# A change to a kernel

A Trainium2 kernel in raw Bass. Each change is traced through the code before it is run; then its result is given, and at the end why.

## The kernel

This version passes the check below. Parts that the changes do not touch are left out, as marked.

~~~python
from contextlib import ExitStack
import numpy as np
import concourse.bass as bass
from concourse import mybir
from concourse.alu_op_type import AluOpType as ALU
F32 = mybir.dt.float32
BF16 = mybir.dt.bfloat16
F32R = mybir.dt.float32r
ACT = mybir.ActivationFunctionType
AX_X = mybir.AxisListType.X
P = 128
S = 4096
D = 256
HEADS = 16
HD = D // HEADS
QUADS = 4
JH = HEADS // QUADS
CW = 512
CHUNKS = S // CW
TILES = CW // P
HALF = D // P
PARTS = 2
Q_PART = (0, 1, 0)
# ... lines 24 to 26 left out
KROWS = len(Q_PART) * HD
RT = 64
RTILES = P // RT
# ... lines 30 to 35 stand in the diff
SPREADS = 16 * RTILES * TILES
VW = HD + 1
EXPERTS = 8
HID = 1024
HK = HID // P
K_HALVES = (slice(0, HK // 2), slice(HK // 2, HK))
NEG = -3.0e38
EPS = 1e-5
FREE = 1
TASKS = [(g, c) for g in range(QUADS) for c in range(CHUNKS)]
# ... lines 46 to 48 left out
LAST_OF_QUAD = [LAST[CHUNKS * (g + 1) - 1] for g in range(QUADS)]
UNITS = [(n, t, kc, b) for n, (g, c) in enumerate(TASKS) for kc in range(c + 1) for t in range(TILES)
         for b in range(JP)]
# ... lines 52 to 54 left out
KRING = 14
QRING = 6
PROBS = 4
# ... lines 58 to 70 left out
def plan():
    pe_order, act_order, dve_order, sp_order = [], [], [], []
    pe = act = dve = 0.0
    mode = "pair"
    free = {b: 0.0 for b in BANKS}
    reader = {b: None for b in BANKS}
    exp_end, pv_end, rows, main_end = {}, {}, {}, {}
# ... lines 78 to 133 left out
        after = read_by(banks) if banks else None
# ... lines 135 to 212 left out
def build(nc, x, wqk, wvT, woT, lnsb, attnT, attnb, w1, b1, w2, b2, nextT, nextb, cvec, wmod,
          rope, ident, halves, later, ownrows, out):
    parts = nc.dram_tensor("parts_scratch", [PARTS, 2, HD // 2, 2 * JH, QUADS, S], F32, kind="Internal").ap()
    with ExitStack() as whole:
        def sem(name):
            return whole.enter_context(nc.semaphore(name))
        def keep(name, shape, dt=F32):
            return whole.enter_context(nc.sbuf_tensor(name, shape, dt))
# ... lines 221 to 228 left out
        project(nc, sem, bank, whole, dict(
            x=x, wqk=wqk, wvT=wvT, woT=woT, cvec=cvec, wmod=wmod, rope=rope, ident=ident, parts=parts,
            id_f=id_f, mod_bc=mod_bc, mod_col=mod_col, wo_g=wo_g, att_o=att_o, halves=halves, later=later,
            ownrows=ownrows))
# ... lines 233 to 235 left out
def begin(engine, *semaphores):
    for s in semaphores:
        engine.sem_inc(s, FREE)
def alone(engine, passed):
    engine.sem_inc(passed, 1)
# ... lines 241 to 247 left out
def project_block(nc, sem, bank, ctx, a, v_all):
    def sb(name, shape, dt=F32):
        return ctx.enter_context(nc.sbuf_tensor(name, shape, dt))
# ... lines 251 to 263 left out
    xs = sb("xs", [P, 2, TILES, D])
    stats = sb("stats", [P, 2, TILES, 6])
# ... lines 266 to 271 stand in the diff
    qk = sb("qk", [P, 2, 2, CW])
    rot = sb("rot", [P, 2, 2, 2, CW])
    rest = sb("rest", [P, 2, 2, 2, CW])
    pp = [sb(f"p{n + 1}", [P, 2, 2, CW], F32R) for n in range(PARTS)]
    passed_dve, passed_pool, passed_sp = sem("passed_dve"), sem("passed_pool"), sem("passed_sp")
# ... lines 277 to 279 left out
    mod_ps, mod_ev, gate_st, wo_rdy, const_p = sem("mod_ps"), sem("mod_ev"), sem("gate_st"), sem("wo_rdy"), sem("const_p")
    x_in = [sem("x_in0"), sem("x_in1")]
# ... lines 282 to 287 stand in the diff
    cos_done, sin_done, rot_done = sem("cos_done"), sem("sin_done"), sem("rot_done")
    p1_done, p2_done = sem("p1_done"), sem("p2_done")
# ... lines 290 to 292 left out
    def slots(engine, slot):
# ... lines 294 to 297 left out
        for c in range(5, CHUNKS + 1):
            slot(0, c)
    with nc.Block() as block:
        @block.sync
        def _(sp):
            begin(sp, *stored)
            def load_x(i, off):
                if off >= 2:
                    sp.wait_ge(xn_done, TILES * (i * 2 + off - 1))
                    alone(sp, passed_sp)
                sp.dma_start(xs[:, off % 2, :, :],
# ... lines 309 to 317 left out
            def store(i, off, n):
                done = (p1_done, p2_done)[n]
                sp.wait_ge(done, (FREE if n == 1 else 0) + 2 * (i * 2 + off) + 2)
                alone(sp, passed_sp)
                for z in range(2):
                    rows = slice(z * P // 2, (z + 1) * P // 2)
                    for eo in range(2):
                        sp.dma_start(a["parts"][n, eo, :, :, 2 * z:2 * z + 2, bass.ds((i * 2 + off) * CW, CW)]
                                     .rearrange("d h b s -> (d h) b s"),
                                     pp[n][rows, eo, :, :].bitcast(F32)).then_inc(stored[n], 16)
# ... lines 328 to 339 left out
            def slot(i, off):
# ... lines 341 to 344 left out
                if off + 3 < CHUNKS:
# ... lines 346 to 350 left out
            for n in range(PARTS):
                sp.wait_ge(stored[n], FREE + 16 * STORES * CHUNKS)
        @block.gpsimd
        def _(pool):
# ... lines 355 to 357 left out
            def inverse_std(i, off):
                pool.wait_ge(mv_done, TILES * (i * 2 + off + 1))
                if off >= 2:
                    pool.wait_ge(xn_done, TILES * (i * 2 + off - 1))
# ... lines 362 to 370 stand in the diff
                if off:
                    pool.wait_ge(rot_done, 2 * (i * 2 + off - 1))
                for eo in range(2):
                    pool.wait_ge(qk_ev, 2 * (i * 2 + off) + eo + 1)
                    nc.gpsimd.tensor_tensor(rest[:, par, eo, :, :], qk[:, eo, :, :],
                                            cs[:, par, 1:2, :].broadcast_to([P, 2, CW]), ALU.mult)\
                        .then_inc(sin_done, 1)
            def slot(i, off):
                if off < CHUNKS:
                    by_sin(i, off)
                if off + 2 < CHUNKS:
# ... lines 382 to 387 left out
        def _(dve):
            begin(dve, p2_done)
            def moments(i, off):
                par = off % 2
                dve.wait_ge(x_in[par], 16 * (i + off // 2 + 1))
                for t in range(TILES):
# ... lines 394 to 409 stand in the diff
                if off:
                    dve.wait_ge(p2_done, FREE + 2 * (i * 2 + off - 1))
                for eo in range(2):
                    dve.wait_ge(qk_ev, 2 * (i * 2 + off) + eo + 1)
                    nc.vector.tensor_tensor(rot[:, par, eo, :, :], qk[:, eo, :, :],
                                            cs[:, par, 0:1, :].broadcast_to([P, 2, CW]), ALU.mult)\
                        .then_inc(cos_done, 1)
            def rotate(i, off):
                par = off % 2
                dve.wait_ge(sin_done, 2 * (i * 2 + off) + 2)
                dve.wait_ge(cos_done, 2 * (i * 2 + off) + 2)
                for eo in range(2):
                    nc.vector.tensor_tensor(rot[:, par, eo, :, :], rot[:, par, eo, :, :], rest[:, par, 1 - eo, :, :],
                                            ALU.subtract if eo == 0 else ALU.add).then_inc(rot_done, 1)
            def cut(i, off):
                par = off % 2
                dve.wait_ge(rot_done, 2 * (i * 2 + off) + 2)
                dve.wait_ge(stored[1], FREE + 16 * STORES * (i * 2 + off))
                for eo in range(2):
                    dve.wait_ge(p1_done, 2 * (i * 2 + off) + eo + 1)
                    nc.vector.tensor_tensor(pp[1][:, eo, :, :], rot[:, par, eo, :, :], pp[0][:, eo, :, :].bitcast(F32),
                                            ALU.subtract).then_inc(p2_done, 1)
            def modulation():
# ... lines 433 to 441 left out
                for n, k in enumerate((2, 5)):
                    gate = a["mod_bc"][:, k * D:(k + 1) * D]
                    nc.vector.tensor_scalar(gate_s[:, n, :], gate, 0.0, 2.0, ALU.is_ge, ALU.mult).then_inc(gate_st, 1)
                    nc.vector.scalar_tensor_tensor(out=gate_m[:, n, :], in0=gate, scalar=-1.0, in1=gate,
                                                   op0=ALU.mult, op1=ALU.max).then_inc(gate_st, 1)
# ... lines 447 to 450 left out
                for n, k in enumerate((2, 5)):
                    nc.vector.scalar_tensor_tensor(out=a["mod_bc"][:, k * D:(k + 1) * D], in0=gate_s[:, n, :],
                                                   scalar=-1.0, in1=gate_m[:, n, :], op0=ALU.add, op1=ALU.mult)\
                        .then_inc(gate_st, 1)
                dve.wait_ge(gate_st, 8)
                for h in range(HALF):
                    nc.vector.tensor_tensor(a["wo_g"][:, h, :], w_o[:, h, :], a["mod_bc"][:, 2 * D:3 * D], ALU.mult)\
# ... lines 458 to 461 left out
            dve.wait_ge(silu_s, 1)
            nc.vector.reciprocal(c_exp[:, :], c_inv[:, :]).then_inc(silu_s, 1)
# ... lines 464 to 470 stand in the diff
                                        None, ALU.add).then_inc(mod_ev, 1)
            dve.wait_ge(silu_s, 3)
            dve.wait_ge(ones_set, 1)
            for h in range(HALF):
                nc.vector.tensor_scalar(c_wide[:, h, :], ones[:, :], c_silu[:, h:h + 1], None, ALU.mult)\
                    .then_inc(silu_s, 1)
# ... lines 477 to 484 stand in the diff
                    moments(i, off + 2)
                if off:
# ... lines 487 to 490 left out
            modulation()
        @block.scalar
# ... lines 493 to 498 stand in the diff
                    act.wait_ge(v_ps, TILES * (i * 2 + off - 1))
                for h in range(HALF):
                    act.wait_ge(hT_ps, HALF * (i * 2 + off) + h + 1)
                    nc.scalar.activation(hT[:, off % 2, h, :], bank(T_BANKS[h]), ACT.Identity,
                                         bias=a["mod_col"][:, h:h + 1], scale=a["mod_col"][:, 2 + h:3 + h])\
# ... lines 504 to 512 left out
            def take_v(i, off):
                for t in range(TILES):
                    act.wait_ge(v_ps, TILES * (i * 2 + off) + t - t % 2 + 2)
                    nc.scalar.activation(
                        v_all[:, :, bass.ds((i * 2 + off) * TILES + t, 1), :, 0:HD]
                        .rearrange("p g o j d -> p g (o j) d"),
                        bank(V_BANKS[t // 2])[:, (t % 2) * D:(t % 2 + 1) * D]
                        .rearrange("p (g j d) -> p g j d", g=QUADS, j=JH), ACT.Copy).then_inc(v_ev, 1)
            def part1(i, off):
                act.wait_ge(stored[0], FREE + 16 * STORES * (i * 2 + off))
                act.wait_ge(p2_done, FREE + 2 * (i * 2 + off))
                for eo in range(2):
# ... lines 525 to 530 stand in the diff
                    take_qk(i, off)
                if off + 1 < CHUNKS:
                    modulate(i, off + 1)
                if off < CHUNKS:
# ... lines 535 to 538 left out
        def _(pe):
# ... lines 540 to 548 left out
            def turn(i, off):
                pe.wait_ge(xn_done, TILES * (i * 2 + off + 1))
                if off:
                    pe.wait_ge(hT_ev, HALF * (i * 2 + off))
                for h in range(HALF):
# ... lines 554 to 556 left out
                    mm.then_inc(hT_ps, 1)
# ... lines 558 to 591 left out
            pe.wait_ge(hT_ev, HALF * CHUNKS)
# ... lines 593 to 597 left out
            pe.wait_ge(qk_ev, 2 * CHUNKS)
            mod_columns(((2, 3), (3, 4)))
def attend_block(nc, sem, bank, ctx, a, v_all):
    def sb(name, shape, dt=F32):
        return ctx.enter_context(nc.sbuf_tensor(name, shape, dt))
    k_aug = sb("k_aug", [P, JP, KRING, CW], F32R)
    q_aug = sb("q_aug", [P, QRING, JP, CW], F32R)
    prob = sb("prob", [P, PROBS, JH, CW])
    o_sb = sb("o_sb", [P, 2, CW])
    id_h = sb("id_h", [P, RTILES, P], F32R)
    later_h = sb("later_h", [P, RTILES, P], F32R)
    mx = sb("mx", [P, QRING, RTILES, JP, TILES, CHUNKS])
# ... lines 610 to 618 stand in the diff
    score_done, most_done, turn_done, norm_done, pv_done = (sem("score_done"), sem("most_done"), sem("turn_done"),
                                                            sem("norm_done"), sem("pv_done"))
    act_read, dve_read = sem("act_read"), sem("dve_read")
    masks_cut = sem("masks_cut")
    nm_done, cut_done, linv_done = sem("nm_done"), sem("cut_done"), sem("linv_done")
# ... lines 624 to 630 stand in the diff
            def load_parts(to, heads, runs, g, c, done):
                rows = a["parts"][:, :, :, heads, g:g + 1, c * CW:(c + 1) * CW]\
                    .rearrange("n e d (b r) o s -> r (n e d) (b o) s", r=RTILES)
                for r in range(RTILES):
                    for block, part, blocks in runs:
                        first = r * RT + block * HD
                        sp.dma_start(to[first:first + blocks * HD].bitcast(F32), rows[r, part * HD:(part + blocks) * HD])\
                            .then_inc(done, 16)
            def load_keys(k):
# ... lines 640 to 645 stand in the diff
                load_parts(q_aug[:, n % QRING, :, :], slice(0, JH), Q_RUNS, *TASKS[n], q_in[n % QRING])
            def spread(n):
                sp.wait_ge(act_read, ACT_AT["turn", n, None])
                for r in range(RTILES):
                    rows = slice(r * RT + KROWS, r * RT + ROWS)
                    for t in range(TILES):
                        first = (t * RTILES + r) * MCOLS
# ... lines 653 to 669 stand in the diff
            for kind, n in SP_ORDER:
                if kind == "queries":
                    load_queries(n)
                elif kind == "keys":
                    load_keys(n)
# ... lines 675 to 681 stand in the diff
        @block.tensor
        def _(pe):
# ... lines 684 to 689 left out
            def scores(s, b, banks, after):
# ... lines 691 to 696 left out
                keys = k_aug[:, b, key_slot(n, kb // TILES)[0], kb % TILES * P:(kb % TILES + 1) * P]
                for r in range(RTILES):
                    rows = slice(r * RT, r * RT + ROWS)
                    mm = nc.tensor.matmul(bank(banks[r])[:, q0:CW], keys[rows], q_aug[rows, n % QRING, b, q0:CW],
# ... lines 701 to 711 left out
            def most(i, banks, after):
                n, t, kc, b = UNITS[i]
                width = unit_width(i)
                if t == 0 and b == 0:
                    slot, loaded = key_slot(n, kc)
                    pe.wait_ge(k_in[slot], loaded)
# ... lines 718 to 720 left out
                for r in range(RTILES):
                    rows = slice(r * RT, r * RT + KROWS)
# ... lines 723 to 746 left out
            def values(s):
# ... lines 748 to 753 left out
                for j in range(JH):
                    mm = nc.tensor.matmul(pv[32 * j:32 * j + VW, q0:CW], v_all[:, g, kb, j, :],
                                          prob[:, s % PROBS, j, q0:CW], start=(kb == 0), stop=(s == LAST[n]),
# ... lines 757 to 759 left out
            pe.wait_ge(pad_set, 1)
            pe.wait_ge(pv_zero, 1)
            for kind, i, b, banks, after in PE_ORDER:
# ... lines 763 to 770 stand in the diff
                elif kind == "turn":
                    turn(i, banks, after)
# ... lines 773 to 775 left out
        def _(act):
            def exponent(s, j, from_bank):
                q0 = CW - step_width(s)
# ... lines 779 to 781 left out
                nc.scalar.activation(prob[:, s % PROBS, j, q0:CW], bank(from_bank)[:, q0:CW], ACT.Exp,
                                     scale=float(HD) ** -0.5).then_inc(act_read, 1)
# ... lines 784 to 794 left out
            act.wait_ge(pv_zero, 1)
# ... lines 796 to 803 left out
        def _(dve):
            def most(i, r, from_bank):
                n, t, kc, b = UNITS[i]
                dve.wait_ge(most_done, RTILES * i + r + 1)
                nc.vector.tensor_reduce(mx[:, n % QRING, r, b, t, kc:kc + 1], bank(from_bank)[:, 0:unit_width(i)], AX_X,
                                        ALU.max).then_inc(dve_read, 1)
            def negate(n):
                c = TASKS[n][1]
                dve.wait_ge(dve_read, DVE_AT["most", LAST_UNIT[n], RTILES - 1])
# ... lines 813 to 815 left out
            def norm(n, from_bank):
# ... lines 817 to 821 left out
                nc.vector.tensor_tensor(
# ... lines 823 to 825 left out
                    ALU.mult).then_inc(dve_read, 1)
            nc.vector.memset(pv, 0.0).then_inc(pv_zero, 1)
# ... lines 828 to 835 left out
        def _(pool):
            nc.gpsimd.memset(nm_p[:, :, :].bitcast(F32), 0.0).then_inc(pad_set, 1)
            pool.wait_ge(pad_set, 1)
            pool.wait_ge(masks_in, 32)
# ... lines 840 to 843 left out
            def cut(n):
# ... lines 845 to 849 left out
                nc.gpsimd.tensor_tensor(lo, nm[:, n % QRING, :, :, :], hi.bitcast(F32), ALU.subtract).then_inc(cut_done, 1)
            for n in range(len(TASKS)):
                cut(n)
def feed(nc, sem, bank, a):
    with ExitStack() as ctx:
        x1 = ctx.enter_context(nc.sbuf_tensor("x1", [P, S // P, D], F32))
        xaT = a["att_o"][:, :, :].rearrange("p (c h t) d -> p c h (t d)", c=CHUNKS, h=HALF)
        def weights(name, shape, dt=F32):
            return ctx.enter_context(nc.sbuf_tensor(name, shape, dt))
# ... lines 859 to 863 left out
        with ExitStack() as mine:
            mix_block(nc, sem, bank, mine, a, x1, xaT, e)
        with ExitStack() as mine:
            expert_block(nc, sem, bank, mine, a, x1, xaT, e)
def mix_block(nc, sem, bank, ctx, a, x1, xaT, e):
    def sb(name, shape, dt=F32):
        return ctx.enter_context(nc.sbuf_tensor(name, shape, dt))
# ... lines 871 to 874 left out
    xs = sb("xs2", [P, 2, TILES, D])
    oc = sb("oc", [P, 2, TILES, D])
    oT = sb("oT", [P, 2, HALF, CW])
    stats = sb("stats2", [P, 2, 2, TILES, 6])
# ... lines 879 to 884 stand in the diff
    x3T = sb("x3T", [P, HALF, CW])
    passed_dve, passed_pool, passed_sp = sem("m_passed_dve"), sem("m_passed_pool"), sem("m_passed_sp")
    w_in, x_in, o_in = sem("m_w_in"), [sem("m_x_in0"), sem("m_x_in1")], [sem("m_o_in0"), sem("m_o_in1")]
    half_set = sem("m_half_set")
# ... lines 889 to 894 stand in the diff
    O_BANKS, H_BANKS, X3_BANKS, WO_BANKS = (0, 1), (2, 3), (4, 5), (6, 7)
    SLOTS = CHUNKS + 2
    def there(i, off):
        return not isinstance(i, int) or 0 <= off < CHUNKS
# ... lines 899 to 906 left out
    with nc.Block() as block:
        @block.sync
        def _(sp):
            def load_o(i, off):
                if off >= 2:
                    sp.wait_ge(oT_ps, HALF * (i * 2 + off - 1))
                    alone(sp, passed_sp)
                sp.dma_start(oc[:, off % 2, :, :], a["att_o"][:, bass.ds((i * 2 + off) * TILES, TILES), :])\
                    .then_inc(o_in[off % 2], 16)
            def load_x(i, off):
                if off >= 2:
                    sp.wait_ge(x1_done, FREE + 2 * (i * 2 + off - 1))
# ... lines 919 to 935 left out
            for par in range(2):
                sp.wait_ge(o_in[par], 16 * CHUNKS // 2)
                sp.wait_ge(x_in[par], 16 * CHUNKS // 2)
        @block.tensor
        def _(pe):
# ... lines 941 to 947 left out
            def turn_o(i, off):
# ... lines 949 to 951 left out
                if off >= 3:
                    pe.wait_ge(xa_done, FREE + HALF * (i * 2 + off - 3))
                turn(i, off, O_BANKS, oc[:, off % 2], oT_ps)
            def slot(i, off):
                if there(i, off):
                    pe.wait_ge(oT_ev, HALF * (i * 2 + off + 1))
                    pe.wait_ge(x1_done, FREE + 2 * (i * 2 + off))
# ... lines 959 to 966 left out
                if there(*back):
                    pe.wait_ge(xn_done[1], FREE + TILES * (i * 2 + off - 1))
                    pe.wait_ge(x3T_ev, FREE + HALF * (i * 2 + off - 2))
                    turn(*back, X3_BANKS, xn[:, 1, off % 2], x3_ps)
                if there(i, off + 1):
                    turn_o(i, off + 1)
                if there(i, off - 1):
# ... lines 974 to 976 left out
                    turn(i, off - 1, H_BANKS, h2[:, (off - 1) % 2], h2_ps)
                if there(*back):
                    pe.wait_ge(w_in, 48)
                    pe.wait_ge(x3T_ev, FREE + HALF * (i * 2 + off - 1))
                    if there(i, off + 1):
                        pe.wait_ge(oT_ev, HALF * (i * 2 + off + 2))
                    for m in range(HALF):
                        if not there(i, off + 1):
                            pe.wait_ge(xa_done, FREE + HALF * (off - 3) + m + 1)
# ... lines 986 to 988 left out
                        mm.then_inc(at_ps, 1)
            turn_o(0, 0)
# ... lines 991 to 997 stand in the diff
                for h in range(HALF):
                    act.wait_ge(oT_ps, HALF * (i * 2 + off) + h + 1)
                    nc.scalar.activation(oT[:, off % 2, h, :], bank(O_BANKS[h]), ACT.Copy).then_inc(oT_ev, 1)
            def slot(i, off):
                if there(i, off - 2):
                    act.wait_ge(at_ps, FREE + HALF * (i * 2 + off - 2))
                    for h in range(HALF):
                        act.wait_ge(x3_ps, FREE + HALF * (i * 2 + off - 2) + h + 1)
                        nc.scalar.activation(x3T[:, h, :], bank(X3_BANKS[h]), ACT.Identity,
                                             bias=ln_col[:, HALF + h:HALF + h + 1], scale=ln_col[:, h:h + 1])\
                            .then_inc(x3T_ev, 1)
                if there(i, off + 1):
                    take_o(i, off + 1)
                if there(i, off - 1):
                    if off >= 2:
                        act.wait_ge(xa_done, FREE + HALF * (i * 2 + off - 2))
                    for h in range(HALF):
# ... lines 1015 to 1020 stand in the diff
                        nc.scalar.activation(e["w1_p"][0][:, h, :], e["w1_s"][:, h, :], ACT.Copy).then_inc(e["w1_hi"], 1)
                if off == SLOTS - 3:
# ... lines 1023 to 1025 left out
                            .then_inc(e["w2_hi"], 1)
            take_o(0, 0)
            act.wait_ge(w_in, 48)
# ... lines 1029 to 1035 stand in the diff
                for t in range(TILES):
# ... lines 1037 to 1050 stand in the diff
                    dve.wait_ge(x_in[par], 16 * (i + off // 2 + 1))
                    for b in range(2):
                        dve.wait_ge(wo_ps, 2 * (i * 2 + off) + b + 1)
                        nc.vector.tensor_tensor(
                            x1[:, bass.ds((i * 2 + off) * TILES + 2 * b, 2), :],
                            bank(WO_BANKS[b]).rearrange("p (t d) -> p t d", t=2),
                            xs[:, par, 2 * b:2 * b + 2, :], ALU.add).then_inc(x1_done, 1)
                    dve.wait_ge(x1_done, FREE + 2 * (i * 2 + off) + 2)
                    alone(dve, passed_dve)
                    tile = lambda t: x1[:, bass.ds((i * 2 + off) * TILES + t, 1), :].rearrange("p o d -> p (o d)")
                    moments(0, i, off, tile)
# ... lines 1062 to 1075 stand in the diff
                        dve.wait_ge(at_ps, FREE + HALF * (i * 2 + off - 2) + m + 1)
                        nc.vector.scalar_tensor_tensor(
                            out=xaT[:, bass.ds(i * 2 + off - 2, 1), m, :].rearrange("p o s -> p (o s)"), in0=bank(O_BANKS[m]),
                            scalar=ab_col[:, m:m + 1], in1=h2T[:, par, m, :], op0=ALU.add, op1=ALU.add)\
                            .then_inc(xa_done, 1)
            slots(dve, slot)
        @block.gpsimd
        def _(pool):
            nc.gpsimd.memset(half_neg[:, :], -0.5).then_inc(half_set, 1)
            pool.wait_ge(half_set, 1)
            def inverse_std(k, i, off):
                par = off % 2
                pool.wait_ge(mv_done[k], TILES * (i * 2 + off + 1))
                if off >= 2 or (k == 1 and off >= 1):
                    pool.wait_ge(xn_done[k], (FREE if k else 0) + TILES * (i * 2 + off - 1))
# ... lines 1091 to 1099 stand in the diff
                    inverse_std(0, i, off)
                if there(i, off - 1):
                    inverse_std(1, i, off - 1)
                if there(i, off):
                    pool.wait_ge(xn_done[0], TILES * (i * 2 + off + 1))
                    if off >= 2:
                        pool.wait_ge(h2_ps, HALF * (i * 2 + off - 1))
                        pool.wait_ge(xn_done[1], FREE + TILES * (i * 2 + off - 1))
                    nc.gpsimd.tensor_tensor(
                        h2[:, par, :, :], xn[:, 0, par, :, :],
                        a["mod_bc"][:, 4 * D:5 * D].unsqueeze(1).broadcast_to([P, TILES, D]), ALU.mult).then_inc(scaled, 1)
                    pool.wait_ge(scaled, i * 2 + off + 1)
                    nc.gpsimd.tensor_tensor(
                        h2[:, par, :, :], h2[:, par, :, :],
                        a["mod_bc"][:, 3 * D:4 * D].unsqueeze(1).broadcast_to([P, TILES, D]), ALU.add).then_inc(h2_done, 1)
            slots(pool, slot)
            for h in range(HALF):
                pool.wait_ge(e["w1_hi"], h + 1)
                nc.gpsimd.tensor_tensor(e["w1_p"][1][:, h, :], e["w1_s"][:, h, :], e["w1_p"][0][:, h, :].bitcast(F32),
                                        ALU.subtract).then_inc(e["w1_lo"], 1)
            for n, ks in enumerate(K_HALVES):
                pool.wait_ge(e["w2_hi"], n + 1)
                nc.gpsimd.tensor_tensor(e["w2_p"][1][:, ks, :], e["w2_s"][:, ks, :], e["w2_p"][0][:, ks, :].bitcast(F32),
                                        ALU.subtract).then_inc(e["w2_lo"], 1)
def expert_block(nc, sem, bank, ctx, a, x1, xaT, early):
    def sb(name, shape, dt=F32):
        return ctx.enter_context(nc.sbuf_tensor(name, shape, dt))
# ... lines 1127 to 1143 left out
    passed_sp, passed_pool, passed_dve = sem("e_passed_sp"), sem("e_passed_pool"), sem("e_passed_dve")
# ... lines 1145 to 1164 left out
    with nc.Block() as block:
        @block.sync
        def _(sp):
# ... lines 1168 to 1192 left out
            def slot(i, off):
# ... lines 1194 to 1196 left out
                if off:
                    e = i * 2 + off - 1
                    for b in range(MB):
                        sp.wait_ge(y_done, FREE + 2 * e + b + 1)
# ... lines 1201 to 1206 left out
            sp.dma_start(nb_bc[:, :], a["nextb"].rearrange("(a n) -> a n", a=1).broadcast_to([P, D])).then_inc(w_in, 16)
            slots(sp, slot)
            for b in range(MB):
                sp.wait_ge(y_out[b], FREE + 16 * EXPERTS)
        @block.tensor
        def _(pe):
            def slot(i, off):
# ... lines 1214 to 1225 left out
                if off:
# ... lines 1227 to 1229 left out
                    pe.wait_ge(y_pre, FREE + 2 * (e - 1))
# ... lines 1231 to 1250 left out
        def _(act):
            def high(to, src, done):
                nc.scalar.activation(to, src, ACT.Copy).then_inc(done, 1)
# ... lines 1254 to 1263 left out
            def slot(i, off):
                e = i * 2 + off
                if off < EXPERTS:
# ... lines 1267 to 1269 left out
                    for k in range(HK + 1):
                        if k < HK:
# ... lines 1272 to 1274 left out
                            nc.scalar.activation(hid[:, k % HB, :], bank(k % HB), ACT.Gelu,
                                                 bias=b1_s[:, off % 2, k:k + 1]).then_inc(h_act, 1)
# ... lines 1277 to 1281 left out
                if off:
                    for b in range(MB):
                        act.wait_ge(y_pre, FREE + 2 * (e - 1) + b + 1)
                        act.wait_ge(y_done, FREE + 2 * (e - 1))
# ... lines 1286 to 1288 left out
        def _(dve):
            def cut_x(i, off):
# ... lines 1291 to 1299 left out
                nc.vector.tensor_tensor(lo, tokens, hi.bitcast(F32), ALU.subtract).then_inc(x_lo, 1)
            def slot(i, off):
                e = i * 2 + off
                if off < EXPERTS:
                    if off:
                        dve.wait_ge(e_ps, HALF * e)
                    for k in range(HK):
                        dve.wait_ge(h_hi, e * HK + k + 1)
                        nc.vector.tensor_tensor(hid_p[1][:, k, :], hid[:, k % HB, :], hid_p[0][:, k, :].bitcast(F32),
                                                ALU.subtract).then_inc(h_lo, 1)
                if off < EXPERTS - 1:
                    cut_x(i, off + 1)
                if off:
                    for b in range(MB):
                        dve.wait_ge(n_ps, 2 * (e - 1) + b + 1)
                        dve.wait_ge(y_out[b], FREE + 16 * (e - 1))
# ... lines 1316 to 1318 left out
                    for b in range(MB):
                        dve.wait_ge(y_act, 2 * (e - 1) + b + 1)
                        nc.vector.tensor_tensor(yg[:, b, :, :], yg[:, b, :, :],
                                                a["mod_bc"][:, 5 * D:6 * D].unsqueeze(1).broadcast_to([P, 2, D]),
                                                ALU.mult).then_inc(y_gate, 1)
                    for b in range(MB):
                        dve.wait_ge(y_gate, 2 * (e - 1) + b + 1)
                        nc.vector.tensor_tensor(y[:, b, :, :], yg[:, b, :, :],
                                                x1[:, bass.ds((e - 1) * 2 + 16 * b, 2), :], ALU.add).then_inc(y_done, 1)
                if off < EXPERTS:
                    dve.wait_ge(b2_in[off % 2], 16 * (i + off // 2 + 1))
                    for m in range(HALF):
# ... lines 1331 to 1336 left out
                        nc.vector.tensor_tensor(eo_p[1][:, m, :], eoT[:, m, :], eo_p[0][:, m, :].bitcast(F32),
                                                ALU.subtract).then_inc(e_lo, 1)
# ... lines 1339 to 1346 left out
        def _(pool):
            def slot(i, off):
                e = i * 2 + off
                if 0 < off < EXPERTS:
                    pool.wait_ge(e_ps, HALF * e)
                    for half, ks in enumerate(K_HALVES):
                        pool.wait_ge(w2_hi, 2 * e + half + 1)
                        nc.gpsimd.tensor_tensor(w2_p[1][:, ks, :], w2_s[:, ks, :], w2_p[0][:, ks, :].bitcast(F32),
                                                ALU.subtract).then_inc(w2_lo, 1)
                if off < EXPERTS - 1:
                    pool.wait_ge(h_ps, HK * (e + 1))
                    for h in range(HALF):
                        pool.wait_ge(w1_hi, 2 * (e + 1) + h + 1)
                        nc.gpsimd.tensor_tensor(w1_p[1][:, h, :], w1_s[:, h, :], w1_p[0][:, h, :].bitcast(F32),
                                                ALU.subtract).then_inc(w1_lo, 1)
# ... lines 1362 to 1413 left out
~~~

## The check

Each version is built for the chip and then run in the instruction-level simulator with its race detector on. The run must end, and the outputs must be finite and agree with the reference within bounds. A version can fail by a data race, a semaphore race, a deadlock, NaN or inf, wrong values, a read of memory that it has not written, or a refusal by the build. The simulator fills memory that was never written with NaN and refuses most reads of bytes that still belong to an earlier tile.

## Change 1, to the kernel above

~~~diff
--- before.py
+++ after.py
@@ -30,6 +30,7 @@
 JP = JH // RTILES
 Q_LOADS = 16 * RTILES * len(Q_RUNS)
 K_LOADS = 16 * RTILES * len(K_RUNS)
+ONES_LOADS = 16 * RTILES
 MCOLS = PARTS * JP
 ROWS = KROWS + MCOLS
 NMROWS = TILES * RTILES * MCOLS
@@ -266,6 +267,8 @@
     mv = sb("mv", [P, 2, TILES, 2])
     var_e = sb("var_e", [P, 2, TILES])
     rstd = sb("rstd", [P, 2, TILES])
+    mean_n = sb("mean_n", [P, 2, TILES])
+    shift = sb("shift", [P, 2, TILES])
     xn = sb("xn", [P, TILES, D])
     hT = sb("hT", [P, 2, HALF, CW])
     cs = sb("cs", [P, 2, 2, CW])
@@ -282,6 +285,7 @@
     cs_in = [sem("cs_in0"), sem("cs_in1")]
     st_done, mv_done, var_done, rstd_done, xn_done = (sem("st_done"), sem("mv_done"), sem("var_done"),
                                                       sem("rstd_done"), sem("xn_done"))
+    mean_done, shift_done = sem("mean_done"), sem("shift_done")
     hT_ps, hT_ev = sem("hT_ps"), sem("hT_ev")
     qk_ps, qk_ev = sem("qk_ps"), sem("qk_ev")
     v_ps, v_ev = sem("v_ps"), sem("v_ev")
@@ -362,9 +366,16 @@
                 alone(pool, passed_pool)
                 nc.gpsimd.tensor_scalar(var_e[:, off % 2, :], mv[:, off % 2, :, 1], EPS, None, ALU.add)\
                     .then_inc(var_done, 1)
+                nc.gpsimd.tensor_scalar(mean_n[:, off % 2, :], mv[:, off % 2, :, 0], -1.0, None, ALU.mult)\
+                    .then_inc(mean_done, 1)
                 pool.wait_ge(var_done, i * 2 + off + 1)
                 nc.gpsimd.tensor_tensor(rstd[:, off % 2, :], var_e[:, off % 2, :], half_neg[:, :], ALU.pow)\
                     .then_inc(rstd_done, 1)
+                pool.wait_ge(mean_done, i * 2 + off + 1)
+                pool.wait_ge(rstd_done, i * 2 + off + 1)
+                alone(pool, passed_pool)
+                nc.gpsimd.tensor_tensor(shift[:, off % 2, :], mean_n[:, off % 2, :], rstd[:, off % 2, :], ALU.mult)\
+                    .then_inc(shift_done, 1)
             def by_sin(i, off):
                 par = off % 2
                 pool.wait_ge(cs_in[par], 16 * (i + off // 2 + 1))
@@ -394,16 +405,10 @@
                     nc.vector.bn_stats(stats[:, par, t, :], xs[:, par, t, :]).then_inc(st_done, 1)
                 for t in range(TILES):
                     dve.wait_ge(st_done, TILES * (i * 2 + off) + t + 1)
+                    if off >= 2 and t == 0:
+                        dve.wait_ge(shift_done, i * 2 + off - 1)
                     alone(dve, passed_dve)
                     nc.vector.bn_aggr(mv[:, par, t, :], stats[:, par, t, :]).then_inc(mv_done, 1)
-            def normalise(i, off):
-                par = off % 2
-                dve.wait_ge(rstd_done, i * 2 + off + 1)
-                if off:
-                    dve.wait_ge(hT_ps, HALF * (i * 2 + off))
-                for t in range(TILES):
-                    nc.vector.tensor_scalar(xn[:, t, :], xs[:, par, t, :], mv[:, par, t, 0:1],
-                                            rstd[:, par, t:t + 1], ALU.subtract, ALU.mult).then_inc(xn_done, 1)
             def by_cos(i, off):
                 par = off % 2
                 dve.wait_ge(cs_in[par], 16 * (i + off // 2 + 1))
@@ -464,7 +469,6 @@
             dve.wait_ge(silu_s, 2)
             nc.vector.tensor_tensor(c_silu[:, :], c_col[:, :], c_exp[:, :], ALU.mult).then_inc(silu_s, 1)
             moments(0, 0)
-            normalise(0, 0)
             dve.wait_ge(mod_ps, 1)
             for k, plus in ((0, 0.0), (1, 1.0)):
                 nc.vector.tensor_scalar(a["mod_col"][:, 2 * k:2 * k + 2], bank(QK_BANKS)[:, 2 * k:2 * k + 2], plus,
@@ -477,8 +481,6 @@
             def slot(i, off):
                 if off:
                     rotate(i, off - 1)
-                if off + 1 < CHUNKS:
-                    normalise(i, off + 1)
                 if off < CHUNKS:
                     by_cos(i, off)
                 if off + 2 < CHUNKS:
@@ -493,6 +495,15 @@
         def _(act):
             act.wait_ge(c_in, 16)
             nc.scalar.activation(c_exp[:, :], c_col[:, :], ACT.Exp, scale=-1.0).then_inc(silu_e, 1)
+            def normalise(i, off):
+                par = off % 2
+                act.wait_ge(shift_done, i * 2 + off + 1)
+                if off:
+                    act.wait_ge(hT_ps, HALF * (i * 2 + off))
+                for t in range(TILES):
+                    nc.scalar.activation(xn[:, t, :], xs[:, par, t, :], ACT.Identity, bias=shift[:, par, t:t + 1],
+                                         scale=rstd[:, par, t:t + 1]).then_inc(xn_done, 1)
+            normalise(0, 0)
             act.wait_ge(mod_ev, 2)
             def modulate(i, off):
                 if off >= 2:
@@ -525,6 +536,8 @@
                     act.wait_ge(rot_done, 2 * (i * 2 + off) + eo + 1)
                     nc.scalar.activation(pp[0][:, eo, :, :], rot[:, off % 2, eo, :, :], ACT.Copy).then_inc(p1_done, 1)
             def slot(i, off):
+                if off + 1 < CHUNKS:
+                    normalise(i, off + 1)
                 if off:
                     part1(i, off - 1)
                 if off < CHUNKS:
@@ -610,9 +623,9 @@
     nm = sb("nm", [P, QRING, RTILES, JP, TILES])
     nm_p = sb("nm_p", [P, QRING, P], F32R)
     l_inv = sb("l_inv", [P, 2, TILES, JH, 1])
+    ones_k = sb("ones_k", [MCOLS, JP, CW])
     m_rows = sb("m_rows", [NMROWS, 2, P])
-    masks_in, ones_in, ones_put, pad_set, pv_zero = (sem("masks_in"), sem("ones_in"), sem("ones_put"),
-                                                     sem("pad_set"), sem("pv_zero"))
+    masks_in, ones_in, pad_set, pv_zero = sem("masks_in"), sem("ones_in"), sem("pad_set"), sem("pv_zero")
     k_in = [sem(f"k_in{r}") for r in range(KRING)]
     q_in = [sem(f"q_in{r}") for r in range(QRING)]
     rows_in = [sem(f"rows_in{r}") for r in range(QRING)]
@@ -624,7 +637,7 @@
     pv = bank(PV_BANK)
     def key_slot(n, kc):
         k = TASKS[n][0] * CHUNKS + kc
-        return k % KRING, K_LOADS * (k // KRING + 1)
+        return k % KRING, ONES_LOADS + K_LOADS * (k // KRING + 1)
     with nc.Block() as block:
         @block.sync
         def _(sp):
@@ -640,6 +653,10 @@
                 if k >= KRING:
                     sp.wait_ge(score_done, JH * (LAST_OF_QUAD[(k - KRING) // CHUNKS] + 1))
                 load_parts(k_aug[:, :, k % KRING, :], slice(JH, 2 * JH), K_RUNS, k // CHUNKS, k % CHUNKS, k_in[k % KRING])
+                if k < KRING:
+                    for r in range(RTILES):
+                        rows = slice(r * RT + KROWS, r * RT + ROWS)
+                        sp.dma_start(k_aug[rows, :, k, :].bitcast(F32), ones_k[:, :, :]).then_inc(k_in[k], 16)
             def load_queries(n):
                 if n >= QRING:
                     sp.wait_ge(score_done, JH * (LAST[n - QRING] + 1))
@@ -653,17 +670,12 @@
                         sp.dma_start(q_aug[rows, n % QRING, :, t * P:(t + 1) * P].bitcast(F32),
                                      m_rows[first:first + MCOLS, n % 2, :].unsqueeze(1)
                                      .broadcast_to([MCOLS, JP, P])).then_inc(rows_in[n % QRING], 16)
-            sp.dma_start(prob[0:MCOLS, 0, 0:JP, :], a["ownrows"]).then_inc(ones_in, 16)
+            sp.dma_start(ones_k[:, :, :], a["ownrows"]).then_inc(ones_in, 16)
+            load_queries(0)
+            sp.wait_ge(ones_in, 16)
             load_keys(0)
-            load_queries(0)
             sp.dma_start(o_sb[:, 0, 0:RTILES * P], a["halves"].rearrange("p h c -> p (h c)")).then_inc(masks_in, 16)
             sp.dma_start(o_sb[:, 1, 0:RTILES * P], a["later"].rearrange("p h c -> p (h c)")).then_inc(masks_in, 16)
-            sp.wait_ge(ones_in, 16)
-            for r in range(RTILES):
-                rows = slice(r * RT + KROWS, r * RT + ROWS)
-                for b in range(JP):
-                    sp.dma_start(k_aug[rows, b, :, :].bitcast(F32), prob[0:MCOLS, 0, b:b + 1, :]
-                                 .broadcast_to([MCOLS, KRING, CW])).then_inc(ones_put, 16)
             for n in range(1, FETCH):
                 load_keys(n)
                 load_queries(n)
@@ -675,7 +687,7 @@
                 else:
                     spread(n)
             for r in range(KRING):
-                sp.wait_ge(k_in[r], K_LOADS * len(range(r, QUADS * CHUNKS, KRING)))
+                sp.wait_ge(k_in[r], ONES_LOADS + K_LOADS * len(range(r, QUADS * CHUNKS, KRING)))
             for r in range(QRING):
                 sp.wait_ge(q_in[r], Q_LOADS * len(range(r, len(TASKS), QRING)))
                 sp.wait_ge(rows_in[r], SPREADS * len(range(r, len(TASKS), QRING)))
@@ -763,8 +775,6 @@
                 if kind == "most":
                     most(i, banks, after)
                 elif kind == "score":
-                    if i == 0 and b == 0:
-                        pe.wait_ge(ones_put, 16 * RTILES * JP)
                     scores(i, b, banks, after)
                 elif kind == "values":
                     values(i)
@@ -879,6 +889,8 @@
     mv = sb("mv2", [P, 2, 2, TILES, 2])
     var_e = sb("var_e2", [P, 2, 2, TILES])
     rstd = sb("rstd2", [P, 2, 2, TILES])
+    mean_n = sb("mean_n2", [P, 2, 2, TILES])
+    shift = sb("shift2", [P, 2, 2, TILES])
     xn = sb("xn2", [P, 2, 2, TILES, D])
     h2 = sb("h2", [P, 2, TILES, D])
     h2T = sb("h2T", [P, 2, HALF, CW])
@@ -889,6 +901,7 @@
     oT_ps, oT_ev, wo_ps, x1_done = sem("oT_ps"), sem("oT_ev"), sem("wo_ps"), sem("x1_done")
     st_done, mv_done, var_done, rstd_done, xn_done = (
         [sem(f"m_{name}{k}") for k in range(2)] for name in ("st_done", "mv_done", "var_done", "rstd_done", "xn_done"))
+    mean_done, shift_done = ([sem(f"m_{name}{k}") for k in range(2)] for name in ("mean_done", "shift_done"))
     scaled, h2_done = sem("m_scaled"), sem("h2_done")
     h2_ps, x3_ps, h2T_ev, x3T_ev, at_ps, xa_done = (sem("h2_ps"), sem("x3_ps"), sem("h2T_ev"), sem("x3T_ev"),
                                                     sem("at_ps"), sem("xa_done"))
@@ -991,7 +1004,13 @@
             slots(pe, slot)
         @block.scalar
         def _(act):
-            begin(act, x3T_ev)
+            begin(act, x3T_ev, xn_done[1])
+            def normalise(k, i, off, src):
+                par = off % 2
+                act.wait_ge(shift_done[k], i * 2 + off + 1)
+                for t in range(TILES):
+                    nc.scalar.activation(xn[:, k, par, t, :], src(t), ACT.Identity, bias=shift[:, k, par, t:t + 1],
+                                         scale=rstd[:, k, par, t:t + 1]).then_inc(xn_done[k], 1)
             def take_o(i, off):
                 if off >= 2:
                     act.wait_ge(wo_ps, 2 * (i * 2 + off - 1))
@@ -1015,6 +1034,15 @@
                         act.wait_ge(h2_ps, HALF * (i * 2 + off - 1) + h + 1)
                         nc.scalar.activation(h2T[:, (off - 1) % 2, h, :], bank(H_BANKS[h]), ACT.Copy)\
                             .then_inc(h2T_ev, 1)
+                if there(i, off):
+                    if off >= 2:
+                        act.wait_ge(scaled, i * 2 + off - 1)
+                    normalise(0, i, off, lambda t: x1[:, bass.ds((i * 2 + off) * TILES + t, 1), :]
+                              .rearrange("p o d -> p (o d)"))
+                if there(i, off - 1):
+                    if off >= 2:
+                        act.wait_ge(x3_ps, FREE + HALF * (i * 2 + off - 2))
+                    normalise(1, i, off - 1, lambda t: h2[:, (off - 1) % 2, t, :])
                 if off == SLOTS - 4:
                     act.wait_ge(e["w1_in"], 16)
                     for h in range(HALF):
@@ -1029,7 +1057,7 @@
             slots(act, slot)
         @block.vector
         def _(dve):
-            begin(dve, x1_done, xa_done, xn_done[1])
+            begin(dve, x1_done, xa_done)
             dve.wait_ge(w_in, 48)
             def moments(k, i, off, src):
                 par = off % 2
@@ -1037,14 +1065,10 @@
                     nc.vector.bn_stats(stats[:, k, par, t, :], src(t)).then_inc(st_done[k], 1)
                 for t in range(TILES):
                     dve.wait_ge(st_done[k], TILES * (i * 2 + off) + t + 1)
+                    if t == 0 and off >= 2:
+                        dve.wait_ge(shift_done[k], i * 2 + off - 1)
                     alone(dve, passed_dve)
                     nc.vector.bn_aggr(mv[:, k, par, t, :], stats[:, k, par, t, :]).then_inc(mv_done[k], 1)
-            def normalise(k, i, off, src):
-                par = off % 2
-                dve.wait_ge(rstd_done[k], i * 2 + off + 1)
-                for t in range(TILES):
-                    nc.vector.tensor_scalar(xn[:, k, par, t, :], src(t), mv[:, k, par, t, 0:1],
-                                            rstd[:, k, par, t:t + 1], ALU.subtract, ALU.mult).then_inc(xn_done[k], 1)
             def slot(i, off):
                 par, last = off % 2, (off - 1) % 2
                 if there(i, off):
@@ -1062,14 +1086,6 @@
                 if there(i, off - 1):
                     dve.wait_ge(h2_done, i * 2 + off)
                     moments(1, i, off - 1, lambda t: h2[:, last, t, :])
-                if there(i, off):
-                    if off >= 2:
-                        dve.wait_ge(scaled, i * 2 + off - 1)
-                    normalise(0, i, off, tile)
-                if there(i, off - 1):
-                    if off >= 2:
-                        dve.wait_ge(x3_ps, FREE + HALF * (i * 2 + off - 2))
-                    normalise(1, i, off - 1, lambda t: h2[:, last, t, :])
                 if there(i, off - 2):
                     dve.wait_ge(h2T_ev, HALF * (i * 2 + off - 1))
                     for m in range(HALF):
@@ -1091,9 +1107,16 @@
                 alone(pool, passed_pool)
                 nc.gpsimd.tensor_scalar(var_e[:, k, par, :], mv[:, k, par, :, 1], EPS, None, ALU.add)\
                     .then_inc(var_done[k], 1)
+                nc.gpsimd.tensor_scalar(mean_n[:, k, par, :], mv[:, k, par, :, 0], -1.0, None, ALU.mult)\
+                    .then_inc(mean_done[k], 1)
                 pool.wait_ge(var_done[k], i * 2 + off + 1)
                 nc.gpsimd.tensor_tensor(rstd[:, k, par, :], var_e[:, k, par, :], half_neg[:, :], ALU.pow)\
                     .then_inc(rstd_done[k], 1)
+                pool.wait_ge(mean_done[k], i * 2 + off + 1)
+                pool.wait_ge(rstd_done[k], i * 2 + off + 1)
+                alone(pool, passed_pool)
+                nc.gpsimd.tensor_tensor(shift[:, k, par, :], mean_n[:, k, par, :], rstd[:, k, par, :], ALU.mult)\
+                    .then_inc(shift_done[k], 1)
             def slot(i, off):
                 par = off % 2
                 if there(i, off):
~~~

### Trace

1. The hunks in order.
 - Constants: ONES_LOADS = 32.
 - Projection buffers: `mean_n` and `shift`, [128,2,4] each, with semaphores `mean_done` and `shift_done`.
 - Projection pool: two extra ops in `inverse_std`.
 - Projection DVE: `bn_aggr` gains a `shift_done` wait, and `normalise` is removed.
 - Projection ACT: gains `normalise` as Identity with bias `shift` and scale `rstd`, called first at (0,0) and then at the head of each slot.
 - Attention: `ones_k` [4,2,512] replaces the staging in `prob`. The ones DMAs now count on `k_in`, `ones_put` goes, and key thresholds rise by 32.
 - Mix: the same normalise move for k = 0, 1, and the FREE of `xn_done[1]` moves to ACT.

2. Operands and values. ACT computes func(scale*in + bias), so xs*rstd + (-mean*rstd) equals (xs-mean)*rstd. `shift[:, par, t:t + 1]` and the `rstd` slice are [128,1] fp32 in SBUF, legal pointer operands (the Trainium skill's ScalarE page). The pool ops read only SBUF, with [128,4] shapes on all sides. `mean_n` is written before its read: `pool.wait_ge(mean_done, i * 2 + off + 1)`, and likewise `rstd_done`, precede `shift`.

3. Projection, buffer reuse, chunk 2 (par 0).
 - Does `bn_aggr` overwrite `mv` while pool still reads chunk 0's mean? It waits `shift_done` >= 1. That shift followed `mean_done` 1 and `rstd_done` 1, the latter behind `var_done`, so both `mv` reads are over.
 - Pool rewrites `var_e`, `mean_n`, `rstd` and `shift` after `xn_done` >= 4, when chunk 0's four activations are finished.
 - `stats`: the removed DVE wait used to show earlier aggregation complete. Chunk 2's `bn_stats` waits `x_in`, whose load waits `xn_done` >= 4, which follows `shift_done` and so `mv_done`.
 - `xs` is reloaded behind the same `xn_done`.
 - The single `xn` buffer: ACT for chunk 1 waits `hT_ps` >= 2, turn 0 complete.

4. Projection, is there a cycle?
 - Start: ACT issues c_exp, then `normalise(0, 0)` needs `shift_done` 1. That needs `moments(0, 0)`, which DVE issues after `silu_s` work fed by c_exp and before `dve.wait_ge(mod_ps, 1)`. ACT then takes `mod_ev`. Pool's initial calls are not printed, but the old `normalise(0, 0)` needed the same `inverse_std`.
 - Middle, ACT slot 3: `normalise(4)` needs `shift_done` 5, from pool slot 2 after `by_sin(2)`, needing `qk_ev` 6 from ACT slot 2. It also needs `moments(4)` in DVE slot 2, issued after `rotate(1)` and `by_cos(2)`. `by_cos(2)` needs `p2_done` FREE+2, chunk 0's cut, whose part1 is in ACT slot 1. `moments(4)` needs x chunk 4, loaded after `xn_done` 12, chunk 2, ACT slot 1. `hT_ps` 8 was already required by `modulate(3)` in slot 2. No edge points forward.
 - Last: slot 6 normalises chunk 7. Slots 7 and 8 do none, because `off + 1 < CHUNKS` fails.

5. Attention space. With JP=2, JH=4, MCOLS=4, NMROWS=32, the bytes per partition are: k_aug 57344, q_aug 24576, prob 32768, o_sb 4096, two masks 2048, mx 3072, nm 384, nm_p 3072, l_inv 128, ones_k 4096, m_rows 1024. The sum is 132608.
 Outer tensors as inferred from use: v_all 4*32*4*17*4 = 34816, att_o 32768, wo_g 2048, mod_bc 6144, id_f 512, giving 76288. The total is 208896, plus a small mod_col. The Trainium skill's SBUF page leaves about 208 KiB, 212992, so about 4096 remain. The outer declarations are left out, so this is a sum from uses, not a closed total.

6. Attention ones rows.
 - `ones_k` is filled, then `sp.wait_ge(ones_in, 16)` precedes `load_keys(0)`, so the later DMAs read landed data. Source [4,2,512] matches `k_aug[rows, :, k, :]` [4,2,512], and the content per b is what the old broadcast gave.
 - Could a wait on `k_in[0]` pass early? The first threshold is 32+K_LOADS, exactly everything issued on it (K_LOADS = 16*2*len(K_RUNS)). The second use, k=14, is issued only after `score_done` of the previous quad, and expects 32+2*K_LOADS. Slot 0 ends at 32+3*K_LOADS (keys 0, 14, 28), and the final wait agrees.
 - Score no longer waits `ones_put`. Its rows r*64+48..51 are covered by `pe.wait_ge(k_in[slot], loaded)` in `most` at t=0, b=0, ahead of that task's scores on PE, since scores need the maxima.
 - Refills write only the head rows, so the ones persist for k >= 14. `prob` now has no DMA access to order.

7. Mix, the DVE wait with shifted indices. `moments(1, i, off - 1)` may be called in a register loop with off=2, so inside it off=1 and the new `off >= 2` wait is skipped even for i=1, chunk 3. Is chunk 1's `mv` still being read? Before the call DVE waits `h2_done` >= i*2+off = 4, chunk 3's h2. Pool issued that after `xn_done[1]` >= FREE+TILES*2, so chunk 1 is normalised, after its shift and mean. The ordering comes from h2, not from the new line. The same path orders `stats[1]`. For k=0, DVE's previous-slot `h2_done` wait covers chunk c-2's `xn_done[0]` and hence its `mv_done`.

8. Mix, other reuse.
 - `xn[0]` chunk c: ACT waits `scaled` >= c-1, so chunk c-2 was consumed.
 - `xn[1]` chunk c-1: ACT waits `x3_ps` FREE+2*(c-2), chunk c-3 transposed.
 - `h2` is read by ACT behind `shift_done[1]`, which follows `h2_done` through the moments. Its overwrite waits `xn_done[1]`.
 - `rstd` and `shift` are rewritten only after `xn_done[k]`; the k=1, off=1 case has its own clause. FREE now comes once, from `begin(act, x3T_ev, xn_done[1])`, and DVE's is gone.

9. Mix, a cycle at slot 4?
 - ACT does x3T(2), take_o(5), h2T(3), norm0(4), norm1(3). x3T(2) needs norm1(2), slot 3.
 - h2T(3) needs `h2_ps` 3, so h2(3) in pool slot 3, so norm0(3) in ACT slot 3 and `mv_done[1]` for chunk 2 in DVE slot 3.
 - norm0(4) needs x1(4), from `wo_ps` 4, fed by take_o(4) in slot 3. norm1(3) needs DVE `moments(1, 3)` after h2(3).
 - DVE's xa(2) needs h2T(2) and `at_ps` 2, which need x3T(2) and take_o(5), both ahead of the normalises on ACT. No cycle.
 - Tail: at slot 8, norm1(7) runs and norm0 is skipped. At slot 9 neither runs.

10. Weighing. Every moved read has a writer and a wait, and the removed DVE waits are replaced through `xn_done`, `x_in` and `h2_done`. The riskiest new access is the mix `bn_aggr` into `mv[1]` with its wait skipped in the loop; `dve.wait_ge(h2_done, i * 2 + off)`, with pool's `xn_done[1]` wait before h2, closes it. The residue is the SBUF margin of about 4 KiB and the unprinted prologues. The forecast is that the version passes.

Verdict before the run: it passes the check (chance of passing: 85 in 100).

### Result

The version passed the check.

## Why change 1 passed

A near version failed with a data race:

~~~text
RaceCondition: Single-core race (core 0)
WRITE(prob) without proper synchronization with prior op READ(prob) that updates k_in3 to 96, but this WRITE only waited on k_in3 >= 0. The prior op is SDMA packets on HWDGE queue of SP (qSPDynamicHW) engines 0,1,2,3 (#133 on engine 0).
Prior Instruction I-1385 :  SP DMACopy out=[dt.float32@k_aug_set+1607168:[[14336, 4], [7168, 2], [1, 512]]] in=[dt.float32@prob_set:[[8192, 4], [512, 2], [1, 512]]] queue=qSPDynamicHW mode=Copy oob_is_err=True cce_op=AluOpType.bypass single_packet=False ant_dge_precooked=False  update:S[k_in3]+=16
[cut]
~~~

From that version to this one:

~~~diff
--- before.py
+++ after.py
@@ -624,4 +624,5 @@
     nm_p = sb("nm_p", [P, QRING, P], F32R)
     l_inv = sb("l_inv", [P, 2, TILES, JH, 1])
+    ones_k = sb("ones_k", [MCOLS, JP, CW])
     m_rows = sb("m_rows", [NMROWS, 2, P])
     masks_in, ones_in, pad_set, pv_zero = sem("masks_in"), sem("ones_in"), sem("pad_set"), sem("pv_zero")
@@ -656,5 +657,5 @@
                     for r in range(RTILES):
                         rows = slice(r * RT + KROWS, r * RT + ROWS)
-                        sp.dma_start(k_aug[rows, :, k, :].bitcast(F32), prob[0:MCOLS, 0, 0:JP, :]).then_inc(k_in[k], 16)
+                        sp.dma_start(k_aug[rows, :, k, :].bitcast(F32), ones_k[:, :, :]).then_inc(k_in[k], 16)
             def load_queries(n):
                 if n >= QRING:
@@ -670,5 +671,5 @@
                                      m_rows[first:first + MCOLS, n % 2, :].unsqueeze(1)
                                      .broadcast_to([MCOLS, JP, P])).then_inc(rows_in[n % QRING], 16)
-            sp.dma_start(prob[0:MCOLS, 0, 0:JP, :], a["ownrows"]).then_inc(ones_in, 16)
+            sp.dma_start(ones_k[:, :, :], a["ownrows"]).then_inc(ones_in, 16)
             load_queries(0)
             sp.wait_ge(ones_in, 16)
~~~

The weakest place is the source of the ones rows. Key slots are filled one by one up to `k < KRING`, and the PE waits `k_in[slot]` only for the slot it uses. The first `ACT.Exp` into `prob[:, s % PROBS, j, q0:CW]` needs slot 0's keys for its own scores, and no printed wait holds it for every later slot. `ones_k` keeps the source away from that write: after `sp.wait_ge(ones_in, 16)` it is only read.

The near version read `prob[0:MCOLS, 0, 0:JP, :]` instead. The message names that DMA: its output offset 1607168 is 112*14336 + 3*512, so partition 112 (r = 1) of key slot 3, and 96 on `k_in3` is 64 of parts plus 2*16 of ones. The racing WRITE(prob) had waited on `k_in3 >= 0`, that is, not at all. Its instruction is cut from the message; likely it is an exponent, as nothing else printed writes `prob` after the ones load.

In the starting kernel `pe.wait_ge(ones_put, 16 * RTILES * JP)` stood before the first score, so every read of `prob` had landed before any exponent. The change removes that wait, and `ones_k` takes over its job. The message sets the full count, 96 on `k_in3`, against the 0 that was waited for, and this agrees with the Trainium skill's DMA page: the full semaphore count shows that a DMA's data has landed, an intermediate value does not.

The trace in hindsight. The forecast was right. Step 6 decided it: "`prob` now has no DMA access to order", together with `ones_in` ahead of the first copy and thresholds that cover every increment on the slot. Step 10 ranked the mix `bn_aggr` as riskiest, while the near version broke at the ones source. Step 5 recounts to 132608 + 76288 = 208896, leaving about 4,000 below about 208 KiB; the build's acceptance settles the space doubt. Step 5 inferred the outer shapes, step 4 assumed unprinted initial pool calls, and step 6 rested on an unprinted `PE_ORDER` and unprinted key runs; the pass shows that the space, the pool calls and the order hold in the build and the simulator, but it does not confirm the inferred shapes or the exact margin, and a chip was not run.

To carry over. When a single wait covering all copies out of a borrowed buffer is split into per-slot waits, check that the buffer's next writer still waits for every one of those reads, or that the source is no longer shared.
